# A change to a kernel

A Trainium2 kernel in raw Bass. Each change is traced through the code before it is run; then its result is given, and at the end why.

## The inputs

From the reference program:

~~~python
kernel_name = 'mk_sandwich_d2_jaxref_r8_8b0e7a'
~~~

The reference program's inputs, by name, type and shape:

~~~text
L0_attn_hidden_states: float32 [8, 256, 128]
L0_attn_Wq: float32 [128, 128]
L0_attn_bq: float32 [128]
L0_attn_Wqa: float32 [128, 16]
L0_attn_bqa: float32 [16]
L0_attn_Wk: float32 [128, 128]
L0_attn_bk: float32 [128]
L0_attn_Wka: float32 [128, 16]
L0_attn_bka: float32 [16]
L0_attn_Wt: float32 [128, 128]
L0_attn_bt: float32 [128]
L0_ffn_Wqkv: float32 [6, 128, 3072]
L0_ffn_q_scale: float32 [6, 64]
L0_ffn_k_scale: float32 [6, 64]
L0_ffn_Wo: float32 [6, 1024, 128]
L0_ffn_ln_g: float32 [6, 128]
L0_ffn_ln_b: float32 [6, 128]
L0_ffn_W1: float32 [6, 128, 682]
L0_ffn_b1: float32 [6, 682]
L0_ffn_W2: float32 [6, 341, 128]
L0_ffn_b2: float32 [6, 128]
L1_attn_W_left: float32 [256, 128]
L1_attn_conv_w: float32 [256, 1, 4]
L1_attn_conv_b: float32 [256]
L1_attn_W_delta: float32 [256, 256]
L1_attn_b_delta: float32 [256]
L1_attn_W_B: float32 [16, 256]
L1_attn_W_C: float32 [16, 256]
L1_attn_A_log: float32 [16]
L1_attn_W_right: float32 [256, 128]
L1_attn_ln_g: float32 [256]
L1_attn_ln_b: float32 [256]
L1_attn_W_out: float32 [128, 256]
L1_ffn_gate_w: float32 [128, 8]
L1_ffn_w1: float32 [8, 128, 512]
L1_ffn_w2: float32 [8, 512, 128]
~~~

## The kernel

This version passes the check below. Parts that the changes do not touch are left out, as marked.

~~~python
from contextlib import ExitStack
import numpy as np
import concourse.bass as bass
from concourse import mybir
F32 = mybir.dt.float32
ALU = mybir.AluOpType
ACT = mybir.ActivationFunctionType
AX = mybir.AxisListType
B, S, C = 8, 256, 128
T = B * S
CH = 512
NCH = T // CH
H0, DH0 = 16, 8
DEPTH, HEADS, DH, WIN = 6, 16, 64, 32
INNER = HEADS * DH
NP = HEADS // 2
UNIT = 512
NU = T // UNIT
# ... lines 19 to 26 left out
def view(buf, col, *pattern, p0=0, rows=128):
    a = buf[p0:p0 + rows, 0:1]
    return bass.AP(a.tensor, a.offset + col, [[a.ap[0][0], rows]] + [list(x) for x in pattern])
# ... lines 30 to 44 left out
    def sb(self, name, cols, rows=128):
        return self.mem.enter_context(self.nc.sbuf_tensor(name, [rows, cols], F32))
# ... lines 47 to 51 left out
class Norm:
# ... lines 53 to 70 left out
    def root(self, act, bank, eps, c):
        act.wait_ge(self.var, self.n + c + 1)
        act.activation(self.q[:, self.cols(c)], bank[:, :], ACT.Ln, bias=eps).then_inc(self.rs0, 1)
        act.wait_ge(self.rs0, self.n + c + 1)
        act.activation(self.q[:, self.cols(c)], self.q[:, self.cols(c)], ACT.Exp, scale=-0.5).then_inc(self.rs, 1)
    def scale(self, dve, dst, c):
        dve.wait_ge(self.cen, self.n + c + 1)
        dve.wait_ge(self.rs, self.n + c + 1)
        dve.tensor_tensor(dst[:, self.cols(c)], self.c[:, self.cols(c)], self.q[:, self.cols(c)], ALU.mult).then_inc(self.out, 1)
# ... lines 80 to 95 left out
    def vector_scale(self, dve, dst, add_to=None, added=None):
        for c in range(NCH):
            if add_to is not None and c:
                self.add(dve, dst, add_to, added, c - 1)
            self.scale(dve, dst, c)
# ... lines 101 to 103 left out
    for to, of in pairs:
        eng.dma_start(to, of).then_inc(sem, 16)
    return 16 * len(pairs)
def additive_attention(nc, io, x, con):
    scale = 1.0 / float(np.sqrt(DH0))
    with Pool(nc) as m:
# ... lines 110 to 116 left out
        sb = m.sb("a_sb", 2, rows=H0)
        rc, raw = m.sb("a_rcp", B), m.sb("a_raw", B)
# ... lines 119 to 161 left out
        def _(act):
# ... lines 163 to 171 left out
            for turn in range(2):
                for b in range(B):
                    if b % 2 == 0:
                        act.wait_ge(s_low, turn * NCH + b // 2 + 2)
                    act.activation(w[:, b * S:b * S + S], bank[b // 2][0:H0, (b % 2) * S:(b % 2) * S + S], ACT.Exp,
                                   scale=scale, bias=low[:, b:b + 1], accum_out=sm[:, b:b + 1]).then_inc(s_exp, 1)
            for b in range(B):
                if b % 2 == 0:
                    act.wait_ge(s_pooled, NCH + b // 2 + 1)
                act.activation(h[:, b * S:(b + 1) * S], q[:, b * S:(b + 1) * S], ACT.Copy,
                               scale=pool_k[:, b:b + 1]).then_inc(s_wv, 1)
            n2.scalar(act, bank, con.eps)
        @block.vector
        def _(dve):
# ... lines 186 to 188 left out
            dve.tensor_scalar(sb[:, :], sbias[:, :], scale, None, ALU.mult).then_inc(s_low, 1)
            dve.wait_ge(s_low, 1)
            for turn, (src, pooled) in enumerate(((q, pool_q), (k, pool_k))):
                for c in range(NCH):
# ... lines 193 to 196 left out
                    dve.tensor_scalar(mx[:, two], mx[:, two], sbias[:, turn:turn + 1], -scale, ALU.add,
                                      ALU.mult).then_inc(s_max, 1)
                    dve.wait_ge(s_max, 2 * n + 2)
                    dve.tensor_scalar(low[:, two], mx[:, two], sb[:, turn:turn + 1], None, ALU.add).then_inc(s_low, 1)
                for c in range(NCH):
# ... lines 202 to 205 left out
                        dve.wait_ge(s_q, c + 1)
                    dve.tensor_tensor(prod[:, a], bank[4 + c][:, :], src[:, a], ALU.mult).then_inc(s_prod, 1)
                    dve.wait_ge(s_prod, 3 * n + 2)
                    dve.tensor_reduce(raw[:, two], view(prod, c * CH, [S, 2], [1, S]), AX.X, ALU.add).then_inc(s_prod, 1)
                    dve.wait_ge(s_prod, 3 * n + 3)
                    dve.tensor_tensor(pooled[:, two], raw[:, two], rc[:, two], ALU.mult).then_inc(s_pooled, 1)
                    dve.wait_ge(s_pooled, n + 1)
                    if turn == 0:
                        dve.wait_ge(s_k, c + 1)
                        for b in (2 * c, 2 * c + 1):
                            dve.tensor_scalar(k[:, b * S:(b + 1) * S], k[:, b * S:(b + 1) * S], pool_q[:, b:b + 1],
                                              None, ALU.mult).then_inc(s_mqk, 1)
                dve.wait_ge(s_mqk, B)
            for c in range(NCH):
                dve.wait_ge(s_tmm, c + 1)
                dve.scalar_tensor_tensor(out=prod[:, c * CH:(c + 1) * CH], in0=bank[c][:, :], scalar=bias[:, 2:3],
                                         in1=q[:, c * CH:(c + 1) * CH], op0=ALU.add, op1=ALU.add).then_inc(s_y, 1)
            dve.wait_ge(s_y, NCH)
            n2.vector_centre(dve, bank, prod)
            n2.vector_scale(dve, h, x, s_x)
def need(eng, sem, value):
    if not isinstance(value, int) or value > 0:
        eng.wait_ge(sem, value)
def local_attention(nc, io, x, con):
    NI = DEPTH * NU
    LAST = NI - 1
    with Pool(nc) as m:
        YB = S + 1
        y = m.sb("y_t", B * YB)
        flat = m.sb("f_flat", T)
        ps = m.mem.enter_context(nc.psum_tensor("f_ps", [128, 8 * CH], F32))
        wq, wk, wv, wo = (m.sb(f"f_{n}", INNER) for n in ("wq", "wk", "wv", "wo"))
        w1, w2 = m.sb("f_w1", 2 * DI), m.sb("f_w2", 3 * C)
        cols = m.sb("f_cols", DEPTH * 13)
        fcol = m.sb("f_fcol", 9)
        base_c, base_s = m.sb("f_basec", 2 * S), m.sb("f_bases", 2 * S)
        tab_c, tab_s = m.sb("f_tabc", 2 * S), m.sb("f_tabs", 2 * S)
        same_head, ident = m.sb("f_same", C), m.sb("f_ident", C)
        mask, halves = m.sb("f_mask", 4 * 64), m.sb("f_halves", 2)
        maskb = m.mem.enter_context(nc.sbuf_tensor("f_maskb", [128, 4 * 64], mybir.dt.bfloat16))
        identb = m.mem.enter_context(nc.sbuf_tensor("f_identb", [128, C], mybir.dt.bfloat16))
# ... lines 247 to 253 stand in the diff
        mx, sm, rc = m.sb("f_max", 8), m.sb("f_sum", 8), m.sb("f_rcp", 8)
        ptz = m.sb("f_ptz", 8 * 96)
        o = m.sb("f_o", NP * UNIT)
        cen, sq2, xn = (m.sb(f"f_{n}", UNIT) for n in ("cen", "sq2", "xn"))
        gate, hid = m.sb("f_gate", 3 * UNIT), m.sb("f_hid", 3 * UNIT)
# ... lines 259 to 265 stand in the diff
        tokens = lambda u, g: view(y, 2 * u * YB + g, [YB, 2], [1, S], p0=64 * g, rows=64)
        Y0, H0_, G0 = NU, 1, 1
        GBANK = (2, 0, 1)
        n2_out = o[:, T:2 * T]
        n2_bank = [bank(4 + c) for c in range(NCH)]
        added = m.sem("f_added")
        ended = lambda c: NI - NU + c + 1 + Y0
        def iterations(eng, slot, behind):
            for j in range(5, 8):
                slot(-1, NU - 1, j, False, True, False)
            for j in range(8):
                slot(0, 0, j, True, True, False)
            with eng.Fori(0, DEPTH - 1) as turn:
                for c in range(1, NU + 1):
                    for j in range(8):
                        slot(turn * NU + c, c % NU, j, True, True, True)
            for i in range(NI - NU + 1, LAST):
                for j in range(8):
                    slot(i, i % NU, j, True, True, True)
            for j in range(8):
                slot(LAST, NU - 1, j, True, False, True)
            for j in range(8):
                slot(NI, 0, j, False, False, True)
                behind(j)
        consts = [(cols[:, :], io["f_cols"]), (base_c[:, :], io["k_cos"]), (base_s[:, :], io["k_sin"]),
                  (same_head[:, :], io["k_same"]), (ident[:, :], io["k_ident"]), (mask[:, :], io["k_mask"]),
                  (halves[:, :], io["k_halves"])]
        n_const = 16 * len(consts)
        NL = NU * NP
        def load_in(sp, r, k):
            half = slice(k * CH, k * CH + CH)
            sp.dma_start(wq[:, half], io["f_wq"][r][:, half]).then_inc(sem[f"wqk{k}"], 16)
            sp.dma_start(wk[:, half], io["f_wk"][r][:, half]).then_inc(sem[f"wqk{k}"], 16)
            sp.dma_start(wv[:, half], io["f_wv"][r][:, half]).then_inc(sem[f"wv{k}"], 16)
        def load_out(sp, r):
            sp.dma_start(wo[:, :], io["f_wo"][r]).then_inc(sem["wo"], 16)
        def load_ffn(sp, r):
            sp.dma_start(w1[:, :], io["f_w1"][r]).then_inc(sem["w1"], 16)
            sp.dma_start(w2[:, :], io["f_w2"][r]).then_inc(sem["w2"], 16)
        def half_of(buf, g):
            a = buf[g:g + 1, 0:1]
            return bass.AP(a.tensor, a.offset, [[2 * a.ap[0][0], 64], [1, 2 * UNIT]])
        def swap(sp, n):
            need(sp, sem["raw"], n + 1)
# ... lines 310 to 325 stand in the diff
                if not first and n == 11:
                    need(sp, sem["h_mm"], r * NU * 3)
                    need(sp, sem["w2_mm"], r * NU)
                    load_ffn(sp, r)
                for k in range(2):
                    if more and n == NL - 5 + 4 * k:
                        need(sp, sem["a_mm"], r * NL + n + 1)
                        need(sp, sem["v_mm"], r * NL + n + 1)
                        load_in(sp, r + 1, k)
        n1 = Norm(m, con, "f_ln1", (o, o[:, T:2 * T]))
        n1_banks = [bank(k) for k in range(8)]
        n2 = Norm(m, con, "f_ln2", (v, v[:, T:2 * T]))
        body = ExitStack()
        block = body.enter_context(nc.Block())
        @block.sync
        def _(sp):
            load(sp, sem["const"], consts)
            load_in(sp, 0, 0)
            load_in(sp, 0, 1)
            load_out(sp, 0)
            load_ffn(sp, 0)
            layer(sp, 0, True, True)
            with sp.Fori(1, DEPTH - 1) as r:
                layer(sp, r, False, True)
            layer(sp, DEPTH - 1, False, False)
        @block.tensor
        def _(pe):
            def gather(sm_, value):
                if not isinstance(value, int) or value > 0:
                    pe.wait_ge(sm_, value)
                    pe.sem_inc(sem["seen"], 1)
            def values(i, m, q):
                need(pe, sem["y2"], i - NU + 1 + Y0)
                need(pe, sem[f"wv{q // 4}"], (i // NU) * 16 + 16)
                need(pe, sem["v"], i * 8 + q)
                if q == 0:
                    need(pe, sem["gelu"], i * 3 - 6 + 1 + G0)
                for b in range(2):
                    at = (2 * m + b) * YB + 64 * (q % 4)
                    mm = pe.matmul(view(ps, 2 * CH, [1, CH], p0=64 * b, rows=64), y[:, at:at + 64],
                                   wv[:, CH * (q // 4):CH * (q // 4) + CH], start=True, stop=True)
                mm.then_inc(sem["v_mm"], 1)
            def project(i, m, j):
                need(pe, sem["y2"], i - NU + 1 + Y0)
                need(pe, sem[f"wqk{j // 4}"], (i // NU) * 32 + 32)
                if j == 0:
                    need(pe, sem["gelu"], i * 3 - 6 + 3 + G0)
                need(pe, sem["ln"], i * 8 + j)
                pe.matmul(pair_of(ps, 0), wq[:, 128 * j:128 * j + 128], shifted(m), start=True, stop=True)
                pe.matmul(pair_of(ps, CH), wk[:, 128 * j:128 * j + 128], shifted(m), start=True,
# ... lines 376 to 381 stand in the diff
                            to = 64 * h if b == 0 else 64 - 64 * h
                            mm = pe.matmul(view(ps, CH * b + S * t, [1, S], p0=to, rows=64),
                                           same_head[64 * h:64 * h + 64, 64 * h:64 * h + 64],
                                           sq[64 * h:64 * h + 64, UNIT * t + S * b:UNIT * t + S * b + S], start=True, stop=True)
                mm.then_inc(sem["n_mm"], 1)
            def scores(i, j):
                gather(sem["qk"], i * 8 + j + 1)
                gather(sem["p"], i * 8 + j)
                if isinstance(i, int) and i + j == 0:
                    pe.wait_ge(sem["zero"], 2)
                    pe.sem_inc(sem["seen"], 1)
                t = qk[j % 2]
                for h in range(2):
                    pe.matmul(view(ps, (4 + h) * CH, [1, 256]), identb[:, :], maskb[:, :], start=True, stop=False,
                              skip_group_check=True)
                for w in range(UNIT // WIN):
                    for h in range(2):
                        keys = (view(t, KOFF + WIN * w, [-WIN, 2], [1, WIN], p0=64 * h, rows=64) if w % 2 == 0
                                else view(t, KOFF + WIN * (w - 1), [1, 2 * WIN], p0=64 * h, rows=64))
                        four, b = w // 4 % 2, w // 8
                        mm = pe.matmul(view(ps, (4 + h) * CH + (2 * four + b) * 64, [1, 64], p0=WIN * (w % 4), rows=WIN),
                                       t[64 * h:64 * h + 64, WIN * w:WIN * w + WIN], keys, start=False, stop=True,
                                       skip_group_check=True)
                mm.then_inc(sem["s_mm"], 1)
            def turn(i, j):
                need(pe, sem["p"], i * 8 + j + 1)
                need(pe, sem["ptz"], i * 8 + j)
                need(pe, sem["o"], i * 8 + j)
                for t in range(4):
                    mm = pe.transpose(view(ps, 6 * CH + 128 * t, [1, 128]), s[j % 2][:, 128 * t:128 * t + 128], ident[:, :])
                mm.then_inc(sem["t_mm"], 1)
            def mix(i, j):
                gather(sem["ptz"], i * 8 + j + 1)
                gather(sem["o"], i * 8 + j)
                if j % 4 == 0:
                    gather(sem["v"], i * 8 + j + 4)
                for p in range(4):
                    n = 96 if p < 3 else 64
                    for h in range(2):
                        for b in range(2):
                            mm = pe.matmul(view(ps, (6 + b) * CH + S * b + 64 * p, [1, n], p0=64 * h, rows=64),
                                           v[64 * b:64 * b + 64, p * INNER + 128 * j + 64 * h:p * INNER + 128 * j + 64 * h + 64],
# ... lines 424 to 426 left out
            def wo_part(i, lo, hi):
                need(pe, sem["o"], i * 8 + hi)
                if lo == 0:
                    need(pe, sem["wo"], (i // NU) * 16 + 16)
                    need(pe, sem["y2"], i + Y0)
                for j in range(lo, hi):
                    mm = pe.matmul(bank(3), wo[:, 128 * j:128 * j + 128], o[:, UNIT * j:UNIT * j + UNIT],
# ... lines 434 to 442 left out
            def gate_mm(i, f):
                if f == 0:
                    need(pe, sem["xn"], i + 1)
                    need(pe, sem["w1"], (i // NU) * 16 + 16)
# ... lines 447 to 455 left out
            def w2_mm(i):
                need(pe, sem["w2"], (i // NU) * 16 + 16)
                need(pe, sem["hid"], i * 3 + 3 + H0_)
                for f, (f0, n) in enumerate(FB):
                    mm = pe.matmul(bank(3), w2[0:n, f * C:f * C + C], hid[0:n, f * UNIT:f * UNIT + UNIT],
                                   start=(f == 0), stop=(f == 2))
                mm.then_inc(sem["w2_mm"], 1)
            def slot(i, m, j, run, more, before):
                k = i - 1
                has, u, a = (run, i, j + 2) if j < 6 else (more, i + 1, j - 6)
                had1, u1, b1 = (run, i, j - 1) if j >= 1 else (before, k, 7)
                had2, u2, b2 = (run, i, j - 2) if j >= 2 else (before, k, j + 6)
                mu, mk = (m if j < 6 else (m + 1) % NU), (m - 1) % NU
                if run:
                    scores(i, j)
                if before and j == 6:
                    need(pe, sem["ln"], i * 8 + 8 if run else 0)
# ... lines 473 to 476 left out
                if has:
# ... lines 478 to 486 left out
                if before and j == 3:
                    mean(k, mk)
                if before and j == 4:
                    variance(k)
                if before and j == 6:
                    hid_mm(k, 1)
                if before and j == 7:
                    w2_mm(k)
                if has:
                    norms(u, a)
                if had1:
                    turn(u1, b1)
                if before and j == 5:
                    if run:
                        need(pe, sem["v"], i * 8 + 8)
                    gate_mm(k, 0)
                    hid_mm(k, 0)
                if before and j == 6:
                    hid_mm(k, 2)
            n1.tensor(pe, con.ones, n1_banks, x)
            pe.wait_ge(sem["const"], n_const)
            pe.wait_ge(sem["zero"], 1)
            pe.wait_ge(n1.out, n1.n + NCH)
            def behind(j):
                if j == 6:
                    n2.var_mm(pe, con.ones, n2_bank[0], 0)
                if j == 7:
                    n2.var_mm(pe, con.ones, n2_bank[1], 1)
                for c in {2: range(3), 7: range(3, 4)}.get(j, ()):
                    pe.wait_ge(sem["flat"], c + 1)
                    n2.mean_mm(pe, con.ones, n2_bank[c], flat, c)
                if j == 7:
                    n2.var_mm(pe, con.ones, n2_bank[2], 2)
                    n2.var_mm(pe, con.ones, n2_bank[3], 3)
            iterations(pe, slot, behind)
        @block.scalar
        def _(act):
            def value_copy(i, q):
                need(act, sem["v_mm"], i * 8 + q + 1)
                if q % 4 == 0:
                    need(act, sem["pv_mm"], i * 8 - 4 + q)
                act.activation(view(v, INNER * (q % 4) + CH * (q // 4), [1, CH]), bank(2), ACT.Copy).then_inc(sem["v"], 1)
# ... lines 529 to 545 stand in the diff
                need(act, sem["pv_mm"], i * 8 + j)
                act.activation(view(ptz, 32, [96, 8], [1, 32]), view(ps, 6 * CH + 32, [64, 8], [1, 32]), ACT.Copy)
                act.activation(view(ptz, 0, [96, 8], [1, 32]), view(ps, 6 * CH, [64, 8], [1, 32]), ACT.Copy,
                               scale=halves[:, 0:1])
                act.activation(view(ptz, 64, [96, 7], [1, 32]), view(ps, 6 * CH + 64, [64, 7], [1, 32]), ACT.Copy,
                               scale=halves[:, 1:2]).then_inc(sem["ptz"], 1)
            def out_copy(i, j):
                need(act, sem["pv_mm"], i * 8 + j + 1)
                if j == 0:
                    need(act, sem["wo_mm"], i)
                act.activation(view(o, UNIT * j, [S, 2], [1, S]), view(ps, 6 * CH, [CH + S, 2], [1, S]),
                               ACT.Copy).then_inc(sem["o"], 1)
            def gelu(i, f):
                n = FB[f][1]
                need(act, sem["g_mm"], i * 3 + f + 1)
                act.activation(gate[0:n, f * UNIT:f * UNIT + UNIT], view(ps, GBANK[f] * CH, [1, CH], rows=n),
                               ACT.Gelu, bias=fcol[0:n, 5 + f:6 + f]).then_inc(sem["gelu"], 1)
            def slot(i, m, j, run, more, before):
                k = i - 1
                has, u, a = (run, i, j + 2) if j < 6 else (more, i + 1, j - 6)
                had1, u1, b1 = (run, i, j - 1) if j >= 1 else (before, k, 7)
                had2, u2, b2 = (run, i, j - 2) if j >= 2 else (before, k, j + 6)
                if j == 0 and m == 1:
                    nc.scalar.preload_act_table_set(ACT_SET)
                if before and j == 6:
                    gelu(k, 1)
                    gelu(k, 2)
                    nc.scalar.preload_act_table_set(ACT_SET)
                if before and j == 4:
                    need(act, sem["cen"], k + 1)
                    act.activation(sq2[:, :], cen[:, :], ACT.Square).then_inc(sem["sq2"], 1)
                if run:
                    need(act, sem["shift"], i * 8 + j + 1)
                    act.activation(view(ps, 4 * CH, [CH, 2], [1, S]), view(s[j % 2], 0, [S, 2], [1, S]),
                                   ACT.Exp, scale=8.0).then_inc(sem["exp"], 1)
                if had2 and j == 6:
                    out_copy(u2, b2)
                if has:
                    raw_copy(u, a)
                if had2 and j != 6:
                    out_copy(u2, b2)
                if has:
                    value_copy(u, a)
                if before and j == 4:
                    need(act, sem["var"], k + 1)
                    act.activation(sq2[:, :], bank(3), ACT.Ln, bias=con.eps).then_inc(sem["ln2"], 1)
                    need(act, sem["ln2"], k + 1)
                    act.activation(bank(3), sq2[:, :], ACT.Exp, scale=-0.5).then_inc(sem["rs2"], 1)
                if before and j == 5:
                    need(act, sem["scaled"], k + 1)
                    act.activation(xn[:, :], xn[:, :], ACT.Identity, scale=fcol[:, 0:1], bias=fcol[:, 1:2]).then_inc(sem["xn"], 1)
                if has:
                    inverse_norm(u, a)
                if had1:
                    spread(u1, b1)
                if before and j == 5:
                    gelu(k, 0)
            nc.scalar.preload_act_table_set(ACT_SET)
            n1.scalar(act, n1_banks, con.eps)
            act.wait_ge(sem["const"], n_const)
            def behind(j):
                if j == 5:
                    for c in range(3):
                        n2.square(act, c)
                if j == 6:
                    n2.root(act, n2_bank[0], con.eps, 0)
                if j == 7:
                    n2.root(act, n2_bank[1], con.eps, 1)
                    n2.square(act, 3)
                    n2.root(act, n2_bank[2], con.eps, 2)
                    n2.root(act, n2_bank[3], con.eps, 3)
# ... lines 617 to 636 stand in the diff
            def tables(i):
                need(dve, sem["straight"], i * 8)
                need(dve, sem["turned"], i * 8)
                for k in range(2):
                    for tab, base, n in ((tab_c, base_c, 0), (tab_s, base_s, 1)):
# ... lines 642 to 657 stand in the diff
                t = s[j % 2]
                need(dve, sem["s_mm"], i * 8 + j + 1)
                dve.tensor_reduce(view(mx, 0, [4, 2], [1, 4]), view(ps, 4 * CH, [CH, 2], [64, 4], [1, 64]), AX.X,
                                  ALU.max).then_inc(sem["max"], 1)
                need(dve, sem["max"], i * 8 + j + 1)
                need(dve, sem["t_mm"], i * 8 + j - 1)
# ... lines 664 to 675 stand in the diff
            def hidden(i, f):
                n = FB[f][1]
                need(dve, sem["h_mm"], i * 3 + f + 1)
                need(dve, sem["gelu"], i * 3 + f + 1 + G0)
                dve.scalar_tensor_tensor(out=hid[0:n, f * UNIT:f * UNIT + UNIT], in0=view(ps, 3 * CH, [1, CH], rows=n),
                                         scalar=fcol[0:n, 2 + f:3 + f], in1=gate[0:n, f * UNIT:f * UNIT + UNIT],
                                         op0=ALU.add, op1=ALU.mult).then_inc(sem["hid"], 1)
            def slot(i, m, j, run, more, before):
                k = i - 1
                has, u, a = (run, i, j + 2) if j < 6 else (more, i + 1, j - 6)
                next1, u1, a1 = (run, i, j + 1) if j < 7 else (more, i + 1, 0)
                mk = (m - 1) % NU
                if run:
                    soft_a(i, j)
                if before and j == 6:
# ... lines 691 to 702 stand in the diff
                    need(dve, sem["wo_mm"], k + 1)
                    for g in range(2):
                        ins = dve.tensor_tensor(tokens(mk, g), tokens(mk, g), pair_of(ps, 3 * CH, 64 * g, 64), ALU.add)
                    ins.then_inc(sem["y1"], 1)
                if before and j == 3:
                    need(dve, sem["gelu"], k * 3 + G0)
                    dve.tensor_scalar(fcol[:, :], cols[:, bass.ds((k // NU) * 13 + 4, 9)], 1.0, None, ALU.mult).then_inc(sem["fcol"], 1)
# ... lines 710 to 717 stand in the diff
                    dve.tensor_tensor(xn[:, :], cen[:, :], bank(3), ALU.mult).then_inc(sem["scaled"], 1)
                if before and j == 7:
                    need(dve, sem["w2_mm"], k + 1)
                    for g in range(2):
                        ins = dve.scalar_tensor_tensor(out=tokens(mk, g), in0=pair_of(ps, 3 * CH, 64 * g, 64),
                                                       scalar=fcol[64 * g:64 * g + 64, 8:9], in1=tokens(mk, g),
                                                       op0=ALU.add, op1=ALU.add)
                    ins.then_inc(sem["y2"], 1)
            dve.sem_inc(sem["y2"], Y0)
            dve.sem_inc(sem["hid"], H0_)
            dve.sem_inc(sem["gelu"], G0)
            dve.memset(view(y, 0, [YB, B], [1, 1], p0=64, rows=64), 0.0)
            for t in qk:
                mm = dve.memset(t[:, UNIT:KOFF], 0.0)
            mm.then_inc(sem["zero"], 1)
            n1.vector_centre(dve, n1_banks, x)
            for c in range(NCH):
                dve.wait_ge(n1.cen, n1.n + c + 1)
                dve.wait_ge(n1.rs, n1.n + c + 1)
                for g in range(2):
                    ins = dve.tensor_tensor(tokens(c, g), pair_of(n1.c, c * CH, 64 * g, 64),
                                            pair_of(n1.q, c * CH, 64 * g, 64), ALU.mult)
                ins.then_inc(n1.out, 1)
            dve.wait_ge(n1.out, n1.n + NCH)
            dve.wait_ge(sem["zero"], 1)
            dve.wait_ge(sem["const"], n_const)
            dve.tensor_copy(maskb[:, :], mask[:, :])
            dve.tensor_copy(identb[:, :], ident[:, :]).then_inc(sem["zero"], 1)
            def behind(j):
                for c in {1: range(3), 7: range(3, 4)}.get(j, ()):
                    dve.wait_ge(sem["y2"], ended(c))
                    for g in range(2):
                        ins = dve.tensor_scalar(pair_of(flat, c * CH, 64 * g, 64), tokens(c, g), 1.0, None, ALU.mult)
                    ins.then_inc(sem["flat"], 1)
                for c in {3: range(3), 7: range(3, 4)}.get(j, ()):
                    dve.wait_ge(sem["flat"], c + 1)
                    n2.centre(dve, n2_bank[c], flat, c)
                for c in range(NCH if j == 7 else 0):
                    n2.scale(dve, n2_out, c)
                    n2.add(dve, n2_out, x, added, c)
            iterations(dve, slot, behind)
        body.close()
def state_space(nc, io, x, con):
    BF16 = mybir.dt.bfloat16
    K = DN // 128
    with Pool(nc) as m:
        ps = m.mem.enter_context(nc.psum_tensor("s_ps", [128, 8 * CH], F32))
# ... lines 765 to 779 left out
        sem = {n: m.sem("s_" + n) for n in (
            "load pick left_mm left conv xl right_mm gate dpre_mm dpre dabs dexp dlog bc_mm bc split "
            "a_in a0 a1 a2 zero dx fin b_mm c_mm c_in decay drive scan prod acc gated mean cen sq var lv rstd nrm aff o_mm o").split()}
# ... lines 783 to 800 left out
        def _(pe):
# ... lines 802 to 857 left out
            pe.wait_ge(sem["split"], 12)
            spread(0, 0, 0)
            for b, (h, k) in enumerate(BLOCKS):
# ... lines 861 to 873 left out
                if b + 1 < len(BLOCKS):
                    if b == 1:
                        pe.wait_ge(sem["split"], 24)
# ... lines 877 to 903 left out
        def _(act):
# ... lines 905 to 935 left out
            act.activation(ae[:, :], ae[:, :], ACT.Exp, scale=-1.0).then_inc(sem["a1"], 1)
            act.wait_ge(sem["a1"], 1)
            act.activation(al[:, :], ae[:, :], ACT.Ln, bias=1.0).then_inc(sem["a2"], 1)
            def soft(h):
                for k in range(K):
                    a = slice(k * T + h * H, k * T + h * H + H)
                    act.wait_ge(sem["dabs"], 2 * K * (h + 1))
                    act.activation(left[:, a], left[:, a], ACT.Exp, scale=-1.0).then_inc(sem["dexp"], 1)
                    act.wait_ge(sem["dexp"], h * K + k + 1)
                    act.activation(left[:, a], left[:, a], ACT.Ln, bias=1.0).then_inc(sem["dlog"], 1)
# ... lines 946 to 951 left out
            def step(h, k, i, n, par):
                need(act, sem["scan"], i)
                act.activation(view(ps, DB * CH + 1, [S, B // 2], [1, S - 1]),
                               view(delta, k * T + h * H + 1, [S, B // 2], [1, S - 1]),
                               ACT.Exp, scale=aneg[:, bass.ds(n, 1)]).then_inc(sem["decay"], 1)
# ... lines 957 to 973 left out
            def affine(c):
                for k in range(K):
                    act.wait_ge(sem["nrm"], K * c + k + 1)
                    act.activation(ysum[:, part(k, c)], ysum[:, part(k, c)], ACT.Identity, scale=cols[:, 8 * k + 6:8 * k + 7],
                                   bias=cols[:, 8 * k + 7:8 * k + 8]).then_inc(sem["aff"], 1)
            for c in range(NCH):
                a = slice(c * CH, c * CH + CH)
                act.wait_ge(sem["var"], c + 1)
                act.activation(z[:, a], bank(c), ACT.Ln, bias=con.eps).then_inc(sem["lv"], 1)
                act.wait_ge(sem["lv"], c + 1)
                act.activation(z[:, a], z[:, a], ACT.Exp, scale=-0.5).then_inc(sem["rstd"], 1)
# ... lines 985 to 992 left out
        def _(pool):
            pool.wait_ge(sem["load"], n_load)
            pool.tensor_copy(pick[:, :], dx[0:96, :]).then_inc(sem["pick"], 1)
            def step(i, par):
# ... lines 997 to 999 left out
                pool.tensor_tensor(prod[par][:, :], st[par][:, :], cs[par][:, :], ALU.mult).then_inc(sem["prod"], 1)
# ... lines 1001 to 1006 left out
        def _(dve):
# ... lines 1008 to 1010 left out
            for c in range(NCH):
                for k in range(K):
# ... lines 1013 to 1015 left out
                    dve.tensor_scalar(delta[:, part(k, c)], left[:, part(k, c)], tap(3), tap(4), ALU.mult,
                                      ALU.add).then_inc(sem["conv"], 1)
                    for s in range(1, 4):
                        dve.wait_ge(sem["conv"], n + s)
                        dve.scalar_tensor_tensor(out=view(delta, at + s, [S, 2], [1, S - s]),
                                                 in0=view(left, at, [S, 2], [1, S - s]), scalar=tap(3 - s),
                                                 in1=view(delta, at + s, [S, 2], [1, S - s]),
                                                 op0=ALU.mult, op1=ALU.add).then_inc(sem["conv"], 1)
            def split(c):
                a, n = slice(c * CH, c * CH + CH), 6 * c
                dve.wait_ge(sem["bc"], c + 1)
                dve.tensor_copy(parts[0:32, a], bc[:, a]).then_inc(sem["split"], 1)
                dve.wait_ge(sem["split"], n + 1)
                dve.tensor_tensor(res[:, a], bc[:, a], parts[0:32, a], ALU.subtract).then_inc(sem["split"], 1)
                dve.wait_ge(sem["split"], n + 2)
                dve.tensor_copy(bc_part[:, a], res[:, a]).then_inc(sem["split"], 1)
                dve.wait_ge(sem["split"], n + 3)
                dve.tensor_tensor(bc[:, a], res[:, a], bc_part[:, a], ALU.subtract).then_inc(sem["split"], 1)
                dve.tensor_copy(parts[32:64, a], bc_part[:, a]).then_inc(sem["split"], 1)
                dve.wait_ge(sem["split"], n + 4)
                dve.tensor_copy(parts[64:96, a], bc[:, a]).then_inc(sem["split"], 1)
            split(0)
            split(1)
# ... lines 1039 to 1043 left out
            dve.tensor_scalar(aneg[:, :], aneg[:, :], -1.0, None, ALU.mult).then_inc(sem["a_in"], 1)
            dve.wait_ge(sem["pick"], 1)
            def drives(h):
                for k in range(K):
# ... lines 1048 to 1055 left out
                    dve.tensor_tensor(dx[:, a], delta[:, a], xl[:, a], ALU.mult).then_inc(sem["dx"], 1)
                dve.wait_ge(sem["dx"], 3 * K * (h + 1))
            drives(0)
            split(2)
# ... lines 1060 to 1062 left out
            def drive(h, k, i, par):
                dve.wait_ge(sem["b_mm"], i + 1)
                need(dve, sem["prod"], i - 1)
                dve.tensor_tensor(st[par][:, :], dx[:, k * T + h * H:k * T + h * H + H], view(ps, BB * CH, [1, H]),
                                  ALU.mult).then_inc(sem["drive"], 1)
            def scan(i, par):
                dve.wait_ge(sem["drive"], i + 1)
                dve.wait_ge(sem["decay"], i + 1)
                dve.tensor_tensor_scan(st[par][:, :], view(ps, DB * CH, [1, H]), st[par][:, :], 0.0, ALU.mult,
                                       ALU.add).then_inc(sem["scan"], 1)
            def gated(b):
# ... lines 1074 to 1076 left out
                dve.tensor_tensor(ysum[:, a], gate[:, a], view(ps, YB * CH, [1, H]), ALU.mult).then_inc(sem["gated"], 1)
# ... lines 1078 to 1081 left out
            for b, (h, k) in enumerate(BLOCKS):
# ... lines 1083 to 1093 left out
                if b == 0:
                    split(3)
# ... lines 1096 to 1102 left out
            for c in range(NCH):
                dve.wait_ge(sem["rstd"], c + 1)
                for k in range(K):
                    dve.wait_ge(sem["sq"], K * c + k + 1)
                    dve.tensor_tensor(ysum[:, part(k, c)], ysum[:, part(k, c)], z[:, c * CH:c * CH + CH], ALU.mult).then_inc(sem["nrm"], 1)
# ... lines 1108 to 1110 left out
def experts(nc, io, x, con):
    BE, HB = B * E8, HID // 128
    with Pool(nc) as m:
        ps = m.mem.enter_context(nc.psum_tensor("e_ps", [128, 8 * CH], F32))
# ... lines 1115 to 1129 left out
        names = ("score max sub exp sum rcp prob zn_mm zn row_mm row top strike mark count slot back_mm sn hot gather xin "
                 "weigh turn_mm back h_mm h y_mm y out_mm out").split()
        sem = {n: m.sem("e_" + n) for n in names}
# ... lines 1133 to 1152 left out
        def _(pe):
# ... lines 1154 to 1173 left out
            def gather(g):
                pe.wait_ge(sem["hot"], 2 * g + 2)
                for b in (2 * g, 2 * g + 1):
                    if b == 0:
                        pe.wait_ge(sem["zn"], 4)
                    if b >= 2:
                        pe.wait_ge(sem["xin"], b - 1)
                    for half in range(2):
                        t = 2 * b + half
                        at = half * 1024 + (b % 2) * CH
                        mm = pe.matmul(bank(b % 2), zn[:, 128 * t:128 * t + 128], hot[g % 2][:, at:at + CH],
                                       start=(half == 0), stop=(half == 1))
                    mm.then_inc(sem["gather"], 1)
# ... lines 1187 to 1196 left out
            gather(0)
            for g in range(4):
                if g < 3:
                    gather(g + 1)
# ... lines 1201 to 1232 left out
        def _(act):
# ... lines 1234 to 1236 left out
            act.activation(pn[:, :], pn[:, :], ACT.Exp).then_inc(sem["exp"], 1)
# ... lines 1238 to 1245 left out
            for g in range(4):
                for b in (2 * g, 2 * g + 1):
                    act.wait_ge(sem["gather"], b + 1)
# ... lines 1249 to 1265 left out
        def _(pool):
            for g in range(4):
                for half in range(2):
# ... lines 1269 to 1271 left out
                    pool.tensor_tensor(view(hotp[g % 2], half * 1024, [CAP, 16], [1, CAP]),
                                       view(hot[g % 2], half * 1024, [CAP, 16], [1, CAP]),
                                       view(pn, half * BE + 2 * g * E8, [1, 16], [0, CAP]), ALU.mult).then_inc(sem["weigh"], 1)
        @block.vector
        def _(dve):
# ... lines 1277 to 1291 left out
            dve.tensor_tensor(p3, p3, view(rc, 0, [1, 16], [0, E8]), ALU.mult).then_inc(sem["prob"], 1)
# ... lines 1293 to 1305 left out
            dve.tensor_tensor(slot[:, :], slot[:, :], mark[:, :], ALU.mult).then_inc(sem["slot"], 1)
# ... lines 1307 to 1312 left out
            for g in range(4):
                for half in range(2):
                    if g >= 2:
                        dve.wait_ge(sem["gather"], 2 * (g - 1))
# ... lines 1317 to 1320 left out
            with dve.Fori(0, E8 // 2) as g:
                for b in range(2):
                    dve.wait_ge(sem["y_mm"], g * 2 + b + 3)
                    for r in range(2):
                        ins = dve.tensor_scalar(yout[64 * b:64 * b + 64, bass.ds(g * 1024 + r * CH, CH)],
                                                view(ps, (4 + b) * CH, [1, CH], p0=64 * r, rows=64), 1.0, None, ALU.mult)
# ... lines 1327 to 1335 left out
        def sb(name, cols, rows=128):
            return ctx.enter_context(nc.sbuf_tensor(name, [rows, cols], F32))
# ... lines 1338 to 1369 left out
def constants():
# ... lines 1371 to 1385 left out
    for name, t in (("k_cos", np.cos(freqs)), ("k_sin", np.sin(freqs) * sign)):
        qk = np.concatenate([(t * xscale).T[order], (t * (f(1.0) / xscale)).T[order]], 1)
        k[name] = np.ascontiguousarray(np.tile(qk, (2, 1)).astype(f))
# ... lines 1389 to 1391 left out
    seen = np.where(own, c % WIN <= i, c % WIN >= i)
    first = seen & (own | (np.arange(128)[:, None] >= WIN))
    k["k_mask"] = np.concatenate([np.where(z, f(0), f(NEG)) for z in (first, first, seen, seen)], 1)
# ... lines 1395 to 1454 left out
~~~

## The check

Each version is built for the chip and then run in the instruction-level simulator with its race detector on. The run must end, and the outputs must be finite and agree with the reference within bounds. A version can fail by a data race, a semaphore race, a deadlock, NaN or inf, wrong values, a read of memory that it has not written, or a refusal by the build. The simulator fills memory that was never written with NaN and refuses most reads of bytes that still belong to an earlier tile. The race detector takes semaphore waits and drains, with what follows from them, as order. Queue order serves between TensorE's matmuls and transposes, except in the row-tile case below; on another engine it does not order a compute instruction's write after an earlier compute instruction's read, whatever the distance. It also counts as data races, when nothing orders them, two engines on one PSUM bank and 32-partition quadrant, reads included; two matmuls from different row tiles of one tiling mode into one bank and quadrant; and two Pool instructions in which different Q7 cores both read or both write the same 16 partitions, the cores being counted from each operand's start partition. A wait on an engine's compute instruction covers its earlier compute instructions. Most reads of SBUF or PSUM bytes last written under another tensor's name are refused, padding included.

## Change 1, to the kernel above

~~~diff
--- before.py
+++ after.py
@@ -247,7 +247,7 @@
         v = m.sb("f_v", 8 * CH)
         raw, sq, shuf = (m.sb(f"f_{n}", 2 * UNIT) for n in ("raw", "sq", "shuf"))
         rot = [m.sb(f"f_rot{b}", 2 * UNIT) for b in range(2)]
-        rn = m.sb("f_rn", 4 * UNIT)
+        rn = [m.sb(f"f_rn{b}", 4 * UNIT) for b in range(2)]
         KOFF = UNIT + WIN
         qk = [m.sb(f"f_qk{b}", KOFF + UNIT) for b in range(2)]
         s = [m.sb(f"f_s{b}", UNIT) for b in range(2)]
@@ -259,7 +259,7 @@
         sem = {n: m.sem("f_" + n) for n in (
             "const wv0 wv1 wqk0 wqk1 wo w1 w2 zero flat v_mm v a_mm raw sq n_mm ln rn shuf turned straight rot qk s_mm max "
             "shift exp sum rcp p t_mm ptz pv_mm o wo_mm y1 mean cen sq2 var ln2 rs2 scaled xn g_mm gelu h_mm hid "
-            "w2_mm y2 fcol tab seen cross").split()}
+            "w2_mm y2 fcol tab seen cross0 cross1").split()}
         bank = lambda k, n=1: view(ps, k * CH, *([[CH, n]] if n > 1 else []), [1, CH])
         pair_of = lambda buf, col, p0=0, rows=128: view(buf, col, [S, 2], [1, S], p0=p0, rows=rows)
         shifted = lambda u: view(y, 2 * u * YB, [YB, 2], [1, S])
@@ -310,16 +310,16 @@
             need(sp, sem["rot"], n)
             for g in range(2):
                 sp.dma_start(half_of(shuf, g), half_of(raw, 1 - g)).then_inc(sem["shuf"], 16)
-        def cross(sp, n):
+        def cross(sp, n, c):
             need(sp, sem["rn"], n + 1)
-            need(sp, sem["qk"], n)
+            t = rn[c % 2]
             for g in range(2):
-                sp.dma_start(view(rn, S, [UNIT, 2], [1, S], p0=64 * g, rows=64),
-                             view(rn, 2 * UNIT, [UNIT, 2], [1, S], p0=64 - 64 * g, rows=64)).then_inc(sem["cross"], 16)
+                sp.dma_start(view(t, S, [UNIT, 2], [1, S], p0=64 * g, rows=64),
+                             view(t, 2 * UNIT, [UNIT, 2], [1, S], p0=64 - 64 * g, rows=64)).then_inc(sem[f"cross{c % 2}"], 16)
         def layer(sp, r, first, more):
             for n in range(NL):
                 swap(sp, r * NL + n)
-                cross(sp, r * NL + n)
+                cross(sp, r * NL + n, n)
                 if not first and n == 6:
                     need(sp, sem["wo_mm"], r * NU)
                     load_out(sp, r)
@@ -376,6 +376,7 @@
                           stop=True).then_inc(sem["a_mm"], 1)
             def norms(i, j):
                 gather(sem["sq"], i * 8 + j + 1)
+                gather(sem["straight"], i * 8 + j + 1)
                 for t in range(2):
                     for b in range(2):
                         for h in range(2):
@@ -529,17 +530,17 @@
             def raw_copy(i, j):
                 need(act, sem["a_mm"], i * 8 + j + 1)
                 need(act, sem["shuf"], (i * 8 + j) * 32)
-                need(act, sem["straight"], i * 8 + j)
                 act.activation(view(raw, 0, [UNIT, 2], [1, UNIT]), bank(0, 2), ACT.Copy).then_inc(sem["raw"], 1)
                 need(act, sem["raw"], i * 8 + j + 1)
                 need(act, sem["n_mm"], i * 8 + j)
                 act.activation(sq[:, :], raw[:, :], ACT.Square).then_inc(sem["sq"], 1)
             def inverse_norm(i, j):
                 need(act, sem["n_mm"], i * 8 + j + 1)
-                need(act, sem["qk"], i * 8 + j)
-                act.activation(view(rn, 0, [UNIT, 4], [1, S]), view(ps, 0, [S, 4], [1, S]), ACT.Ln, scale=float(2.0 ** 20)).then_inc(sem["ln"], 1)
+                need(act, sem["qk"], i * 8 + j - 1)
+                t = rn[j % 2]
+                act.activation(view(t, 0, [UNIT, 4], [1, S]), view(ps, 0, [S, 4], [1, S]), ACT.Ln, scale=float(2.0 ** 20)).then_inc(sem["ln"], 1)
                 need(act, sem["ln"], i * 8 + j + 1)
-                act.activation(view(rn, 0, [UNIT, 4], [1, S]), view(rn, 0, [UNIT, 4], [1, S]), ACT.Exp, scale=-0.5,
+                act.activation(view(t, 0, [UNIT, 4], [1, S]), view(t, 0, [UNIT, 4], [1, S]), ACT.Exp, scale=-0.5,
                                bias=con.lift).then_inc(sem["rn"], 1)
             def spread(i, j):
                 need(act, sem["t_mm"], i * 8 + j + 1)
@@ -617,20 +618,19 @@
             iterations(act, slot, behind)
         @block.gpsimd
         def _(pool):
-            def straight(i, j):
-                need(pool, sem["raw"], i * 8 + j + 1)
+            def turned(i, j):
+                need(pool, sem["shuf"], (i * 8 + j + 1) * 32)
                 need(pool, sem["tab"], i // NU + 1)
-                need(pool, sem["qk"], i * 8 + j - 1)
+                pool.tensor_tensor(view(shuf, 0, [S, 4], [1, S]), view(shuf, 0, [S, 4], [1, S]),
+                                   view(tab_s, 0, [S, 2], [0, 2], [1, S]), ALU.mult).then_inc(sem["turned"], 1)
+                need(pool, sem["turned"], i * 8 + j + 1)
+                need(pool, sem["straight"], i * 8 + j + 1)
                 t = rot[j % 2]
-                pool.tensor_tensor(view(t, 0, [S, 4], [1, S]), view(raw, 0, [S, 4], [1, S]),
-                                   view(tab_c, 0, [S, 2], [0, 2], [1, S]), ALU.mult).then_inc(sem["straight"], 1)
-                need(pool, sem["straight"], i * 8 + j + 1)
-                need(pool, sem["turned"], i * 8 + j + 1)
                 pool.tensor_tensor(t[:, :], t[:, :], shuf[:, :], ALU.add).then_inc(sem["rot"], 1)
             def slot(i, m, j, run, more, before):
                 has, u, a = (run, i, j + 2) if j < 6 else (more, i + 1, j - 6)
                 if has:
-                    straight(u, a)
+                    turned(u, a)
             iterations(pool, slot, lambda j: None)
         @block.vector
         def _(dve):
@@ -642,16 +642,17 @@
                         ins = dve.tensor_scalar(tab[:, k * S:k * S + S], base[:, k * S:k * S + S],
                                                 cols[:, bass.ds((i // NU) * 13 + (2 * k + n), 1)], None, ALU.mult)
                 ins.then_inc(sem["tab"], 1)
-            def rotate(i, j):
-                need(dve, sem["shuf"], (i * 8 + j + 1) * 32)
+            def straight(i, j):
+                need(dve, sem["raw"], i * 8 + j + 1)
                 need(dve, sem["tab"], i // NU + 1)
-                dve.tensor_tensor(view(shuf, 0, [S, 4], [1, S]), view(shuf, 0, [S, 4], [1, S]),
-                                  view(tab_s, 0, [S, 2], [0, 2], [1, S]), ALU.mult).then_inc(sem["turned"], 1)
+                need(dve, sem["qk"], i * 8 + j - 1)
+                dve.tensor_tensor(view(rot[j % 2], 0, [S, 4], [1, S]), view(ps, 0, [S, 4], [1, S]),
+                                  view(tab_c, 0, [S, 2], [0, 2], [1, S]), ALU.mult).then_inc(sem["straight"], 1)
             def normalise(i, j):
                 need(dve, sem["rot"], i * 8 + j + 1)
                 need(dve, sem["rn"], i * 8 + j + 1)
-                need(dve, sem["cross"], (i * 8 + j + 1) * 32)
-                dve.scalar_tensor_tensor(out=view(qk[j % 2], 0, [KOFF, 2], [1, UNIT]), in0=view(rn, 0, [UNIT, 2], [1, UNIT]),
+                need(dve, sem[f"cross{j % 2}"], (i * 4 + j // 2 + 1) * 32)
+                dve.scalar_tensor_tensor(out=view(qk[j % 2], 0, [KOFF, 2], [1, UNIT]), in0=view(rn[j % 2], 0, [UNIT, 2], [1, UNIT]),
                                          scalar=1e12, in1=view(rot[j % 2], 0, [UNIT, 2], [1, UNIT]),
                                          op0=ALU.min, op1=ALU.mult).then_inc(sem["qk"], 1)
             def soft_a(i, j):
@@ -664,12 +665,13 @@
                 dve.tensor_tensor(view(t, 0, [S, 2], [64, 4], [1, 64]), view(ps, 4 * CH, [CH, 2], [64, 4], [1, 64]),
                                   view(mx, 0, [4, 2], [1, 4], [0, 64]), ALU.subtract).then_inc(sem["shift"], 1)
             def soft_b(i, j):
-                t = s[j % 2]
                 need(dve, sem["exp"], i * 8 + j + 1)
                 dve.tensor_reduce(view(sm, 0, [4, 2], [1, 4]), view(ps, 4 * CH, [CH, 2], [64, 4], [1, 64]), AX.X,
                                   ALU.add).then_inc(sem["sum"], 1)
                 need(dve, sem["sum"], i * 8 + j + 1)
                 dve.reciprocal(rc[:, :], sm[:, :]).then_inc(sem["rcp"], 1)
+            def soft_c(i, j):
+                t = s[j % 2]
                 need(dve, sem["rcp"], i * 8 + j + 1)
                 dve.tensor_tensor(view(t, 0, [S, 2], [64, 4], [1, 64]), view(ps, 4 * CH, [CH, 2], [64, 4], [1, 64]),
                                   view(rc, 0, [4, 2], [1, 4], [0, 64]), ALU.mult).then_inc(sem["p"], 1)
@@ -691,12 +693,16 @@
                     hidden(k, 0)
                 if before and j == 7:
                     hidden(k, 2)
+                if j == 6 and more and m == NU - 1:
+                    tables(i + 1)
                 if run:
                     soft_b(i, j)
+                if has:
+                    straight(u, a)
+                if run:
+                    soft_c(i, j)
                 if next1:
                     normalise(u1, a1)
-                if j == 6 and more and m == NU - 1:
-                    tables(i + 1)
                 if before and j == 6:
                     hidden(k, 1)
                 if before and j == 2:
@@ -710,8 +716,6 @@
                     need(dve, sem["mean"], k + 1)
                     need(dve, sem["y1"], k + 1)
                     dve.tensor_tensor(pair_of(cen, 0), shifted(mk), pair_of(ps, 3 * CH), ALU.subtract).then_inc(sem["cen"], 1)
-                if has:
-                    rotate(u, a)
                 if before and j == 4:
                     need(dve, sem["rs2"], k + 1)
                     need(dve, sem["fcol"], k + 1)
~~~

### Trace

1. The diff, hunk by hunk.
- `rn` becomes a list of two 4*UNIT SBUF buffers.
- Semaphore `cross` splits into `cross0` and `cross1`.
- `cross()` gains `c`, picks `rn[c % 2]` and drops its `qk` wait.
- PE `norms` gains `gather(sem["straight"], ...)`.
- ACT `raw_copy` loses its `straight` wait. `inverse_norm` waits for `qk` one lower and writes `rn[j % 2]`.
- Pool `straight` becomes `turned`: in-place `shuf` times `tab_s`, then the add into `rot`.
- DVE `rotate` becomes `straight`, reading PSUM columns 0..1023 (banks 0 and 1) and writing `rot[j % 2]`. `normalise` uses the parity buffers.
- `soft_b` splits into `soft_b` and `soft_c`. `tables` moves before `soft_b`, `straight` sits between the halves, and `rotate` goes.

2. Space. `rn` grows by 2048 fp32, 8192 bytes per partition. The printed buffers of this phase, with the new `rn` and DI taken as at most 384, sum to about 38,150 words. A 2048-word `x` and small constants bring that near 160 KiB, well under the roughly 208 KiB the Trainium skill's SBUF page gives. One more semaphore is small against the 256 on the core, of which some are reserved.

3. Operand legality. `straight` has one PSUM input (`ps`), one SBUF input and an SBUF output. VectorE may take one tensor from PSUM. The pattern `[S, 4], [1, S]` over two banks is the one ACT's Ln reads, and the table operand is as in the old Pool call. Pool's operands are `shuf`, `tab_s` and `rot`, all SBUF, starting at partition 0. Nothing illegal.

4. Can DVE read banks 0/1 while another engine uses them? For n = 8i+j, `straight` waits `raw >= n+1`. That increment sits on ACT's copy out of both banks, which itself waited `a_mm >= n+1`. The Square that follows reads SBUF `raw`. `norms(n)` writes banks 0/1 only after both gathers, `sq` and `straight`, at n+1. Ln(n) follows `n_mm`; `project(n+1)` follows `ln >= n+1`. Order is therefore project, ACT copy, DVE read, norms, Ln. At a unit's end, the gate matmuls into banks 0 and 1 (`GBANK = (2, 0, 1)`) follow `need(pe, sem["ln"], i * 8 + 8)`, hence follow straight(i,7). For u = i+1, a = 0, `raw` follows project, which waits for `gelu`. No bank overlap appears.

5. Does the removed `straight` wait leave `raw` open? Its readers are now Square and the swap DMA. `raw_copy(n)` waits `shuf >= 32n`, so swap n-1 has landed. It waits `a_mm >= n+1`, behind ln n, n_mm n and sq n, so Square n-1 is done. Pool no longer reads `raw`.

6. `shuf` and `rot`. swap(n) waits `rot >= n`, so Pool's add n-1 has read `shuf`. Pool waits `shuf >= 32(n+1)`, then its own `turned` before the add, and `straight >= n+1` for DVE's half. `straight(n)` overwrites `rot[n%2]` after `qk >= n-1`, meaning normalise(n-2) is complete; that in turn waited for add n-2. With n = 2: qk >= 1 is normalise(0). With n = 0 or 1 no wait is emitted and none is needed.

7. Can `rn[n%2]` be overwritten early? Ln(n) waits `qk >= n-1`, so normalise(n-2) has read it, after the crossing DMAs of n-2. Ln writes 0..255, 512..767, 1024..1279 and 1536..1791. The DMA fills 256..511 and 768..1023 from the last two, and normalise reads 0..1023, all written under the same name. The DMA waits `rn >= n+1`, which already implies `qk >= n-1`, so dropping its own `qk` wait leaves no gap.

8. Counts of the split semaphore. NL = 32 is even, so local c and global n share parity. For n = 9 (i=1, j=1) the wait on `cross1` is (4+0+1)*32 = 160; odd n 1,3,5,7,9 give five times 32. For n = 191: (92+3+1)*32 = 3072, which is 96 times 32. Could increments of n+2 meet the wait of n? cross(n+2) needs rn n+3, which needs qk n+1, after normalise(n) passed its wait. Likewise swap(n+1) needs raw n+2 and rot n+1, both after the ACT and Pool waits for swap n.

9. Tables. The prologue slot (-1, NU-1, 6) runs `tables(0)` before `straight(0,0)`, which needs `tab >= 1`: the move is needed, and present. At i = 3, j = 6, tables(4) waits `straight` and `turned` at 32. straight(3,7) was issued in slot 5. turned(3,7) needs swap 31, which needs raw 32 (ACT slot 5), rot 31 (straight(3,6), slot 4) and SP past cross(30), whose rn comes from ACT slot 4. None waits for DVE slot 6. Table reads by both engines are covered before the rewrite.

10. Does the new PE wait close a cycle? In slot j, PE runs scores(j), project(j+2), then norms(j+2). DVE runs soft_a(j), soft_b(j), straight(j+2). soft_b needs ACT's Exp, which precedes raw_copy. ACT's slot-4 start waits for `cen` from DVE slot 3, whose `mean` is in PE slot 3 before norms. In slot 6, hidden(k,0) comes before soft_b and takes h_mm from PE slot 5; hidden(k,1) comes after straight, and its h_mm precedes norms on PE. In slot 7, hidden(k,2) uses the matmul at the end of PE slot 6, which waits for hidden(k,1), already free by then. `w2_mm` in PE slot 7 needs hidden(k,2), ahead of soft_b. soft_a's `t_mm` comes from the previous slot. No cycle. Some PE slot lines are left out but unchanged; their placement is not guessed at.

11. The SP queue: swap(n+1) waits for rot n+1, thus straight n. cross(n) precedes it and needs only rn n+1. The loads at n = 6, 11, 27 and 31 wait for matmuls of earlier slots. inverse_norm(j+2) needs normalise(j), DVE slot j-1. It progresses.

12. The softmax split. soft_c still waits `rcp`. The next reciprocal follows exp, shift, s_mm and `gather(sem["p"], ...)`, so `rc` has been read. `t` is defined in soft_c and not needed in soft_b. `sm` is read before its next write through the `rcp` wait.

13. Values: PSUM holds the projection that ACT copied to `raw`, so the rotation is straight times cos plus swapped times sin, as before. Last trips: with `more` False, slots 6 and 7 of LAST issue no straight, turned or norms on any engine, so counts end at 192 together.

14. Forecast: a pass. The riskiest access is DVE's read of banks 0/1, closed by `need(dve, sem["raw"], i * 8 + j + 1)` before it and `gather(sem["straight"], i * 8 + j + 1)` after it. Residual risk lies in the unprinted slot lines.

Verdict before the run: it passes the check (chance of passing: 88 in 100).

### Result

The version passed the check. It also gave the right result on a Trainium2 chip.

## Why change 1 passed

A near version failed with a semaphore race:

~~~text
SemaphoreRace: SP (I-560) increments semaphore 178:f_cross from 32 to 48 and is not ordered after DVE (I-10002)'s wait for it >= 32, which can be met by SP (I-553) (incremented it to 16), SP (I-554) (incremented it to 32) and also by SP (I-554) (incremented it to 32) and this update: on hardware the wait may pass after either.
~~~

From that version to this one:

~~~diff
--- before.py
+++ after.py
@@ -260,5 +260,5 @@
             "const wv0 wv1 wqk0 wqk1 wo w1 w2 zero flat v_mm v a_mm raw sq n_mm ln rn shuf turned straight rot qk s_mm max "
             "shift exp sum rcp p t_mm ptz pv_mm o wo_mm y1 mean cen sq2 var ln2 rs2 scaled xn g_mm gelu h_mm hid "
-            "w2_mm y2 fcol tab seen cross").split()}
+            "w2_mm y2 fcol tab seen cross0 cross1").split()}
         bank = lambda k, n=1: view(ps, k * CH, *([[CH, n]] if n > 1 else []), [1, CH])
         pair_of = lambda buf, col, p0=0, rows=128: view(buf, col, [S, 2], [1, S], p0=p0, rows=rows)
@@ -313,9 +313,8 @@
         def cross(sp, n, c):
             need(sp, sem["rn"], n + 1)
-            need(sp, sem["qk"], n - 1)
             t = rn[c % 2]
             for g in range(2):
                 sp.dma_start(view(t, S, [UNIT, 2], [1, S], p0=64 * g, rows=64),
-                             view(t, 2 * UNIT, [UNIT, 2], [1, S], p0=64 - 64 * g, rows=64)).then_inc(sem["cross"], 16)
+                             view(t, 2 * UNIT, [UNIT, 2], [1, S], p0=64 - 64 * g, rows=64)).then_inc(sem[f"cross{c % 2}"], 16)
         def layer(sp, r, first, more):
             for n in range(NL):
@@ -653,5 +652,5 @@
                 need(dve, sem["rot"], i * 8 + j + 1)
                 need(dve, sem["rn"], i * 8 + j + 1)
-                need(dve, sem["cross"], (i * 8 + j + 1) * 32)
+                need(dve, sem[f"cross{j % 2}"], (i * 4 + j // 2 + 1) * 32)
                 dve.scalar_tensor_tensor(out=view(qk[j % 2], 0, [KOFF, 2], [1, UNIT]), in0=view(rn[j % 2], 0, [UNIT, 2], [1, UNIT]),
                                          scalar=1e12, in1=view(rot[j % 2], 0, [UNIT, 2], [1, UNIT]),
~~~

Doubling `rn` lets `inverse_norm` wait for `qk` one lower, so the crossing of n+1 may start before `normalise(n)` has passed its wait. With one semaphore that breaks the count.

The near version's message shows this. SP's I-560 raises `f_cross` from 32 to 48 and is not ordered after DVE's wait for 32, normally met by I-553 and I-554. By the counts this is cross(1) against normalise(0): only cross(1) takes the semaphore from 32 to 48, and only normalise(0) waits for 32. There `need(sp, sem["qk"], n - 1)` at n = 1 asks for 0, so no wait is emitted.

The passing version increments `sem[f"cross{c % 2}"]` and waits for `(i * 4 + j // 2 + 1) * 32` on the same parity. The next increment of that semaphore is cross(n+2). It waits for `rn >= n+3`, whose Exp follows `need(act, sem["qk"], i * 8 + j - 1)` of element n+2, so `qk >= n+1`: `normalise(n)` is complete. The SP wait dropped between the two versions was already implied. The kernel before the change kept one semaphore safe with `need(sp, sem["qk"], n)`, an order that its `need(act, sem["qk"], i * 8 + j)` in `inverse_norm` also gave.

The deciding rule lies behind the message: an increment that could also meet a wait must be ordered after it, or after the increments that the wait counts. The Trainium skill's DMA page gives the chip side: two DMAs in flight on one semaphore can fill its count early.

The trace in hindsight. The forecast was right. Step 8 decided it: it asked whether the increments of n+2 could meet the wait of n, and closed that through `rn` n+3 and `qk` n+1. Step 7 closed the buffer reuse.

Step 11 is false where it says the loads at "27 and 31 wait for matmuls of earlier slots". They wait for `a_mm` and `v_mm` of `r * NL + n + 1`, so r*32+28 and r*32+32: the same n that `cross` has just handled. Progress still holds, because ACT issues `value_copy` before `inverse_norm`, so `rn` n+1 implies both.

Step 10 rests partly on left-out lines, the body of `hid_mm` among them. The pass settles its deadlock doubt, and step 2's space estimate.

To carry over. When a DMA's buffer is doubled and its wait on the consumer is dropped or loosened, check that the next increment of the same semaphore is ordered after the consumer's earlier wait, or after the increments that this wait counts. If only the increment two elements later is so ordered, splitting the semaphore by parity too cures it, and so does a wait that orders the next increment.
